# A change to a kernel

A Trainium2 kernel in raw Bass. Each change is traced through the code before it is run; then its result is given, and at the end why.

## The inputs

The reference program's inputs, by name, type and shape:

~~~text
x: float32 [32, 128, 256]
ctx_1024: float32 [32, 128, 256]
g_xattn: float32 [1]
g_ffn: float32 [1]
L0_xattn_Wi: float32 [256, 256]
L0_xattn_bi: float32 [256]
L0_xattn_Wg: float32 [256, 256]
L0_xattn_bg: float32 [256]
L0_xattn_A: float32 [256, 256]
L0_xattn_Bm: float32 [256, 256]
L0_xattn_Wo: float32 [256, 256]
L0_xattn_bo: float32 [256]
L0_xattn_decay: float32 [1, 16, 1]
L0_ffn_w_shared_in: float32 [256, 512]
L0_ffn_w_shared_out: float32 [256, 256]
L0_ffn_w1_shared: float32 [256, 512]
L0_ffn_w2: float32 [8, 256, 256]
L0_ffn_w_gate: float32 [256, 8]
L0_ffn_gate_bias: float32 [8]
~~~

## The kernel

This version passes the check below. Parts that the changes do not touch are left out, as marked.

~~~python
from contextlib import ExitStack
import concourse.bass as bass
from concourse import mybir
F32 = mybir.dt.float32
F32R = mybir.dt.float32r
F16 = mybir.dt.float16
ALU = mybir.AluOpType
ACT = mybir.ActivationFunctionType
AX_X = mybir.AxisListType.X
P = 128
B, S, D = 32, 128, 256
KC = D // P
BLOCKS = P // 32
HEADS = 16
E = 8
STEPS = 8
HALVES = 2
J = STEPS // HALVES
TOK = STEPS * B
TILES = S // STEPS
EPS = 1e-5
WARMUP = 6
PSCALE = 256.0
def gated_layer(nc, x, ctx_in, g_xattn, g_ffn, Wi, bi, Wg, bg, A, Bm, Wo, bo, decay,
                w_shared_in, w_shared_out, w1_shared, w2, w_gate, gate_bias, out):
    with ExitStack() as stack:
        def sb(name, shape, dt=F32):
            return stack.enter_context(nc.sbuf_tensor(name, shape, dt))
        def two(name, shape, dt=F32):
            return [sb(f"{name}{n}", shape, dt) for n in range(2)]
        def one(name, shape, dt=F32):
            return [sb(name, shape, dt)] * 2
        def sem(name):
            return stack.enter_context(nc.semaphore(name))
# ... lines 35 to 42 left out
        BmT = sb("BmT", [P, KC, D])
        split = {}
        for n in ("inp", "gate", "bm", "a", "wo", "so"):
            split[n] = (sb(f"{n}_hi", [P, KC, D], F32R), sb(f"{n}_lo", [P, KC, D], F32R))
        for n in ("sh", "w1"):
            split[n] = (sb(f"{n}_hi", [P, KC, 2 * D], F32R), sb(f"{n}_lo", [P, KC, 2 * D], F32R))
        split["w2"] = (sb("w2_hi", [P, KC, E, D], F32R), sb("w2_lo", [P, KC, E, D], F32R))
        wgate_s = sb("wgate_s", [P, KC, BLOCKS, 32], F32R)
        raw_w2 = [raw_sq[n] for n in ("Wi", "Wg", "Bm", "A")] + [WgT, BmT, sb("raw_w2", [P, KC, D]), raw_sq["Wo"]]
        a16 = (sb("a16_hi", [P, KC, D], F16), sb("a16_lo", [P, KC, D], F16))
        bm_bias = sb("bm_bias", [P, KC, TOK])
        ident = sb("ident", [P, P])
# ... lines 55 to 128 left out
        rec = [stack.enter_context(nc.psum_tensor(f"rec{n}", [P, KC, TOK], F32)) for n in range(2)]
        bank = [stack.enter_context(nc.psum_tensor(f"bank{n}", [P, 512], F32)) for n in range(6)]
# ... lines 131 to 137 left out
        setup_pe = sem("setup_pe")
        setup_dve = sem("setup_dve")
        setup_act = sem("setup_act")
        wide_hi = sem("wide_hi")
        wide_lo = sem("wide_lo")
# ... lines 143 to 149 left out
        gt_ready, inp_ready, cn_ready, cn_hi, cn_lo = (sem(n) for n in ("gt_ready", "inp_ready", "cn_ready", "cn_hi_ready", "cn_lo_ready"))
        bias_in = sem("bias_in")
        bm_done = sem("bm_done")
        ac_done = sem("ac_done")
# ... lines 154 to 178 left out
        BIASES = 16 * 2
        SMALL = 16 * 4
        B_TX, B_WO, B_SO, B_INP, B_GATE, B_T2, B_LG = 1, 4, 0, 2, 3, 0, 3
        B_SHA, B_SHB, B_W1A, B_W1B = 0, 1, 4, 5
        B_PAIR = [4, 1, 2, 4, 5, 3, 5, 1]
        def halves(ap):
            return ap.rearrange("p (s b j) -> p s b j", s=HALVES, b=B)
        def by_time(ap):
            return ap.rearrange("p b (j s) -> p s b j", s=HALVES)
        def step_of(t3, t):
            return t3[:, :, :].rearrange("p c (s b j) -> p c s b j", s=HALVES, b=B)[:, :, t % HALVES, :, t // HALVES]
        def flat(t3):
            return t3.rearrange("p a b -> p (a b)")
        class Static:
            static = True
            def n(self, m):
                return m + 1
            def steps(self, m, t):
                return STEPS * m + t
            def dma(self, m):
                return 16 * (m // 2 + 1)
            def pairs(self, m, n):
                return E * m + n + 1
            def context(self, m):
                return 16 * BLOCKS * (m // 2 + 1)
            def has(self, m):
                return 0 <= m < TILES
            def tile(self, m):
                return m
        class Looped:
            static = False
            def __init__(self, eng, reg):
                self.eng, self.reg, self.known = eng, reg, {}
            def kept(self, key, value):
                if key not in self.known:
                    self.known[key] = self.eng.snap(value)
                return self.known[key]
            def n(self, m):
                return self.kept(("n", m), self.reg * 2 + (m + 1))
            def steps(self, m, t):
                return self.kept(("steps", m, t), self.reg * (2 * STEPS) + (STEPS * m + t))
            def dma(self, m):
                return self.kept(("dma", m // 2), self.reg * 16 + 16 * (m // 2 + 1))
            def pairs(self, m, n):
                return self.kept(("pairs", m, n), self.reg * (2 * E) + (E * m + n + 1))
            def context(self, m):
                return self.kept(("context", m // 2), self.reg * (16 * BLOCKS) + 16 * BLOCKS * (m // 2 + 1))
            def has(self, m):
                return True
            def tile(self, m):
                return self.reg * 2 + m
        FIRST_FULL, LAST_FULL = 3, TILES - 4
        TAIL = range(LAST_FULL + 1, TILES + 3)
        def run(eng, iteration):
            for i in range(1, FIRST_FULL):
                iteration(i, Static())
            with eng.Fori(FIRST_FULL // 2, LAST_FULL // 2) as reg:
                k = Looped(eng, reg)
                iteration(1, k)
                iteration(2, k)
            for i in TAIL:
                iteration(i, Static())
        first = Static()
        block = stack.enter_context(nc.Block())
        @block.sync
        def _(sp):
            def part(t2):
                return t2[:, :].rearrange("(b j) e -> b j e", j=J)
            def load_x(m, k):
                sp.dma_start(x_sb[m % 2][:, :], x_tiles[k.tile(m)]).then_inc(x_in[m % 2], 16)
            def load_xr(i, k):
                sp.dma_start(xr_sb[i % 2][:, :], x_tiles[k.tile(i)]).then_inc(xr_in[i % 2], 16)
            def load_c(m, k):
                for i in range(BLOCKS):
                    sp.dma_start(c_sb[m % 2][32 * i:32 * (i + 1), :, :], c_tiles[k.tile(m), i]).then_inc(c_in[m % 2], 16)
            def square(n, w):
                sp.dma_start(raw_sq[n][:, :, :], w.rearrange("(k p) i -> p k i", p=P)).then_inc(load[n], 16)
# ... lines 256 to 285 left out
            def iteration(i, k):
# ... lines 287 to 298 left out
                if k.has(i - 3):
                    sp.wait_ge(pair_used[E - 1], k.n(i - 3))
                    sp.dma_start(o_tiles[k.tile(i - 3)], acc[(i - 3) % 2][:, :, :].rearrange("p s d -> p (s d)")).then_inc(out_done[(i - 3) % 2], 16)
# ... lines 302 to 305 left out
        def _(pe):
            def transposed(dst, src):
                for kr in range(KC):
                    for kc in range(KC):
                        last = pe.transpose(dst[:, kc * D + kr * P:kc * D + (kr + 1) * P],
                                            src[:, kr, kc * P:(kc + 1) * P], ident[:, :])
                return last
            def composed(dst, right):
                for kc in range(KC):
                    for mk in range(KC):
                        last = pe.matmul(dst[:, kc * D:(kc + 1) * D], raw_sq["Wi"][:, mk, kc * P:(kc + 1) * P],
                                         right[:, mk, :], start=(kc == 0 and mk == 0), stop=(mk == KC - 1),
                                         skip_group_check=True)
                return last
            def feature_product(dst, n, acts, start, col=0, done=None):
                w_hi, w_lo = split[n]
                a_hi, a_lo = acts
                first = start
# ... lines 324 to 332 left out
            def token_product(dst, w, acts, s, start):
                a_hi, a_lo = acts
                first = start
                for kc in range(KC):
                    for a, part in ((a_hi, 0), (a_hi, 1), (a_lo, 0)):
                        last = pe.matmul(dst, a[:, kc, s * P:(s + 1) * P], w(part, kc), start=first,
                                         stop=(kc == KC - 1 and a is a_lo), skip_group_check=True)
                        first = False
                return last
            def recurrence(i, t, k):
                if not k.has(i):
                    return
                o = step_of(rec[i % 2], t)
                pe.wait_ge(uh_ready[t], k.n(i))
                for oc in range(KC):
                    for kc in range(KC):
                        for w in a16:
                            pe.matmul(o[:, oc, :], w[:, kc, oc * P:(oc + 1) * P], u_hi[t % 2][:, kc, :],
                                      start=False, stop=False, skip_group_check=True)
                pe.wait_ge(ul_ready[t], k.n(i))
                for oc in range(KC):
                    for kc in range(KC):
                        last = pe.matmul(o[:, oc, :], a16[0][:, kc, oc * P:(oc + 1) * P], u_lo[t % 2][:, kc, :],
                                         start=False, stop=(kc == KC - 1), skip_group_check=True)
                last.then_inc(sum_done[t], 1)
            def pair(n, m, k):
                q, s = n // 2, n % 2
                if k.static and m == 0:
                    pe.wait_ge(w2_lo, 2 * q + 2)
                last = token_product(bank[B_PAIR[n]][:, :],
                                     lambda part, kc: split["w2"][part][:, kc, 2 * q:2 * q + 2, :].rearrange("p e c -> p (e c)"),
                                     hid_s[m % 2], s, True)
                last.then_inc(pair_done[n], 1)
            def kept_warm(n):
                for _ in range(n):
                    pe.matmul(bank[5][:, 0:P], ident[:, :], ident[:, :], start=True, stop=True)
            def x_transposed(a, k):
                if not k.has(a):
                    return
                if k.has(a - 3):
                    pe.wait_ge(hs_ready, k.n(a - 3))
                pe.wait_ge(xn1_ready, k.n(a))
                for s in range(HALVES):
                    for kc in range(KC):
                        last = pe.transpose(bank[B_TX][:, kc * TOK + s * P:kc * TOK + (s + 1) * P],
                                            xn1[a % 2][:, s, kc * P:(kc + 1) * P], ident[:, :])
                last.then_inc(tx_done, 1)
            def x1_transposed(c, k):
                if not k.has(c):
                    return
                if k.has(c - 1):
                    pe.wait_ge(acc_ready, k.n(c - 1))
                pe.wait_ge(xn2_ready, k.n(c))
                for s in range(HALVES):
                    for kc in range(KC):
                        last = pe.transpose(bank[B_T2][:, kc * TOK + s * P:kc * TOK + (s + 1) * P],
                                            xn2[c % 2][:, s, kc * P:(kc + 1) * P], ident[:, :])
                last.then_inc(t2_done, 1)
            def inp_product(a, k):
                if not k.has(a):
                    return
                if k.has(a - 4):
                    pe.wait_ge(pair_used[2], k.n(a - 4))
                pe.wait_ge(ret_hi, k.n(a))
                pe.wait_ge(ret_lo, k.n(a))
                feature_product(bank[B_INP], "inp", ret_s[a % 2], True).then_inc(inp_done, 1)
            def gate_product(a, k):
                if not k.has(a):
                    return
                if k.has(a - 4):
                    pe.wait_ge(pair_used[5], k.n(a - 4))
                feature_product(bank[B_GATE], "gate", ret_s[a % 2], True).then_inc(gate_done, 1)
            def addend_bm(a, k):
                if not k.has(a):
                    return
                pe.wait_ge(bias_in, k.n(a))
                rec_flat = flat(rec[a % 2][:, :, :])
                feature_product(rec_flat, "bm", ret_s[a % 2], False).then_inc(bm_done, 1)
            def addend_a(a, k):
                if not k.has(a):
                    return
                pe.wait_ge(cn_hi, k.n(a))
                pe.wait_ge(cn_lo, k.n(a))
                feature_product(flat(rec[a % 2][:, :, :]), "a", cn_s[a % 2], False).then_inc(ac_done, 1)
            pe.wait_ge(consts, 1)
            for n in range(WARMUP):
                at = slice((n * P) % (KC * TOK), (n * P) % (KC * TOK) + P)
                pe.matmul(flat(rec[0][:, :, :])[:, at], ident[:, :], ident[:, :], start=(n == 0),
                          stop=(n == WARMUP - 1), skip_group_check=True)
            pe.wait_ge(load["Wi"], 16)
            transposed(bank[3], raw_sq["Wi"]).then_inc(setup_pe, 1)
            pe.wait_ge(load["Wg"], 16)
            transposed(bank[4], raw_sq["Wg"]).then_inc(setup_pe, 1)
            pe.wait_ge(load["Bm"], 16)
            transposed(bank[5], raw_sq["Bm"]).then_inc(setup_pe, 1)
            x_transposed(0, first)
            pe.wait_ge(setup_act, 3)
            composed(flat(rec[1][:, :, :]), WgT).then_inc(setup_pe, 1)
            pe.wait_ge(setup_dve, 2)
            inp_product(0, first)
            pe.wait_ge(load["biases"], BIASES)
            pe.wait_ge(setup_act, 4)
            for n, m in enumerate((WgT, BmT)):
                for oc in range(KC):
                    for mk in range(KC):
                        last = pe.matmul(bank[4][:, n * KC + oc:n * KC + oc + 1], m[:, mk, oc * P:(oc + 1) * P],
                                         cols[:, mk:mk + 1], start=(n == 0 and oc == 0 and mk == 0),
                                         stop=(mk == KC - 1), skip_group_check=True)
            last.then_inc(setup_pe, 1)
            pe.wait_ge(setup_dve, 3)
            gate_product(0, first)
            pe.wait_ge(load["A"], 16)
            transposed(bank[5], raw_sq["A"]).then_inc(setup_pe, 1)
            composed(flat(rec[1][:, :, :]), BmT).then_inc(setup_pe, 1)
            x_transposed(1, first)
            pe.wait_ge(load["Wo"], 16)
            pe.wait_ge(setup_dve, 6)
            transposed(bank[4], raw_sq["Wo"]).then_inc(setup_pe, 1)
            pe.wait_ge(setup_dve, 8)
            addend_bm(0, first)
            addend_a(0, first)
            pe.wait_ge(setup_dve, 9)
            recurrence(0, 0, first)
            inp_product(1, first)
            recurrence(0, 1, first)
            gate_product(1, first)
            recurrence(0, 2, first)
            recurrence(0, 3, first)
            addend_bm(1, first)
            recurrence(0, 4, first)
            x_transposed(2, first)
            recurrence(0, 5, first)
            addend_a(1, first)
            recurrence(0, 6, first)
            recurrence(0, 7, first)
            inp_product(2, first)
            def iteration(i, k):
                a, c, d, e = i + 1, i - 1, i - 2, i - 3
                ahead = k.static and i == 1
                recurrence(i, 0, k)
                if ahead:
                    gate_product(a, k)
                else:
                    x_transposed(a, k)
                if k.has(e):
                    if k.has(d):
                        pe.wait_ge(lg_ready, k.n(d))
                    else:
                        pe.wait_ge(pair_used[5], k.n(e - 1))
                    pair(5, e, k)
                recurrence(i, 1, k)
                if k.has(c):
                    if k.has(d):
                        pe.wait_ge(sil_w_ready, k.n(d))
                    pe.wait_ge(st_hi, k.n(c))
                    pe.wait_ge(st_lo, k.n(c))
                    for s in range(HALVES):
                        last = token_product(bank[B_WO][:, s * D:(s + 1) * D],
                                             lambda part, kc: split["wo"][part][:, kc, :], st_s[c % 2], s, s == 0)
                    last.then_inc(wo_done, 1)
                if k.has(e):
                    if k.has(d):
                        pe.wait_ge(hid_ready, k.n(d))
                    else:
                        pe.wait_ge(pair_used[4], k.n(e))
                    pair(6, e, k)
                recurrence(i, 2, k)
                if ahead:
                    addend_bm(a, k)
                if k.has(d):
                    if k.static and d == 0:
                        pe.wait_ge(so_split, 1)
                    pe.wait_ge(hs_hi, k.n(d))
                    pe.wait_ge(hs_lo, k.n(d))
                    for s in range(HALVES):
                        last = token_product(bank[B_SO][:, s * D:(s + 1) * D],
                                             lambda part, kc: split["so"][part][:, kc, :], hs_s, s, s == 0)
                    last.then_inc(so_done, 1)
                if k.has(e):
# ... lines 512 to 529 left out
                if ahead:
                    addend_a(a, k)
                else:
                    addend_bm(a, k)
# ... lines 534 to 577 left out
                if not ahead:
                    addend_a(a, k)
                if k.has(c):
                    if k.has(d):
# ... lines 582 to 592 left out
        def _(act):
            def tanh_step(i, t, k):
                if k.has(i):
                    if t == 0 and k.has(i - 2):
                        act.wait_ge(st_lo, k.n(i - 2))
                    act.wait_ge(sum_done[t], k.n(i))
                    act.activation(step_of(state[i % 2], t), step_of(rec[i % 2], t), ACT.Tanh,
                                   scale=1.0 / PSCALE).then_inc(st_ready[t], 1)
            def context_squares(a, k):
                if not k.has(a):
                    return
                act.wait_ge(turned, k.n(a))
                if k.has(a - 1):
                    act.wait_ge(r_ready, k.n(a - 1))
                    act.copy(c2[a % 2][:, :, :, 0], r[(a - 1) % 2][:, :, :, STEPS])
                for kc in range(KC):
                    last = act.activation(c2[a % 2][:, kc, :, 1:STEPS + 1],
                                          c_turned[:, :, :].rearrange("p (t k) b -> p k b t", k=KC)[:, kc], ACT.Square)
                last.then_inc(c2_ready, 1)
            def bias_set(a, k):
                if not k.has(a):
                    return
                if k.static and a == 0:
                    act.wait_ge(setup_dve, 6)
                if k.static and a == 1:
                    act.wait_ge(setup_dve, 8)
                if k.has(a - 2):
                    act.wait_ge(st_ready[STEPS - 1], k.n(a - 2))
                act.copy(flat(rec[a % 2][:, :, :]), flat(bm_bias[:, :, :])).then_inc(bias_in, 1)
            def ret_high(a, k):
                if not k.has(a):
                    return
                act.wait_ge(ret_ready, k.n(a))
                if k.has(a - 1):
                    act.wait_ge(bm_done, k.n(a - 1))
                act.copy(flat(ret_s[a % 2][0][:, :, :]), flat(ret[a % 2][:, :, :])).then_inc(ret_hi, 1)
            def inp_biased(a, k):
                if not k.has(a):
                    return
                act.wait_ge(inp_done, k.n(a))
                if k.has(a - 1):
                    act.wait_ge(cn_ready, k.n(a - 1))
                for kc in range(KC):
                    last = act.activation(inp[a % 2][:, kc, :], bank[B_INP][:, kc * TOK:(kc + 1) * TOK],
                                          ACT.Identity, bias=cols[:, kc:kc + 1])
                last.then_inc(inp_ready, 1)
            def gate_tanh(a, k):
                if not k.has(a):
                    return
                act.wait_ge(gate_done, k.n(a))
                if k.has(a - 2):
                    act.wait_ge(uh_ready[STEPS - 1], k.n(a - 2))
                for kc in range(KC):
                    last = act.activation(gt[a % 2][:, kc, :], bank[B_GATE][:, kc * TOK:(kc + 1) * TOK],
                                          ACT.Tanh, bias=half_gate_bias[:, kc:kc + 1], scale=0.5)
                last.then_inc(gt_ready, 1)
            def cn_high(a, k):
                if not k.has(a):
                    return
                act.wait_ge(cn_ready, k.n(a))
                if k.has(a - 1):
                    act.wait_ge(ac_done, k.n(a - 1))
                act.copy(flat(cn_s[a % 2][0][:, :, :]), flat(cn[a % 2][:, :, :])).then_inc(cn_hi, 1)
            def x_normalised(f, k):
                if not k.has(f):
                    return
                act.wait_ge(ln1_shift, k.n(f))
                if k.has(f - 1):
                    act.wait_ge(tx_done, k.n(f - 1))
                for s in range(HALVES):
                    last = act.activation(xn1[f % 2][:, s, :], x_sb[f % 2][:, s * D:(s + 1) * D], ACT.Identity,
                                          bias=nr1[f % 2][:, s:s + 1], scale=rs1[f % 2][:, s:s + 1])
                last.then_inc(xn1_ready, 1)
            def x1_normalised(c, k):
                if not k.has(c):
                    return
                act.wait_ge(ln2_shift, k.n(c))
                if k.has(c - 1):
                    act.wait_ge(t2_done, k.n(c - 1))
                for s in range(HALVES):
                    last = act.activation(xn2[c % 2][:, s, :], x1[c % 2][:, s, :], ACT.Identity,
                                          bias=nr2[c % 2][:, s:s + 1], scale=rs2[c % 2][:, s:s + 1])
                last.then_inc(xn2_ready, 1)
            def w2_high(e):
                act.wait_ge(load["w2"], 16 * E)
                act.copy(split["w2"][0][:, :, e, :], raw_w2[e][:, :, :]).then_inc(ffn2_hi, 1)
            act.wait_ge(consts, 1)
            act.activation(tgf[:, :], minus_half[:, 0:1], ACT.Silu).then_inc(setup_act, 1)
            x_normalised(0, first)
            context_squares(0, first)
            act.wait_ge(setup_pe, 1)
            act.copy(flat(split["inp"][0][:, :, :]), bank[3][:, :]).then_inc(setup_act, 1)
            act.wait_ge(setup_pe, 2)
            act.copy(flat(WgT[:, :, :]), bank[4][:, :]).then_inc(setup_act, 1)
            act.wait_ge(setup_pe, 3)
            act.mul(flat(BmT[:, :, :]), bank[5][:, :], PSCALE).then_inc(setup_act, 1)
            ret_high(0, first)
            act.wait_ge(setup_pe, 4)
            act.copy(flat(split["gate"][0][:, :, :]), flat(rec[1][:, :, :])).then_inc(setup_act, 1)
            x_normalised(1, first)
            act.wait_ge(load["biases"], BIASES)
            inp_biased(0, first)
            bias_set(0, first)
            act.wait_ge(setup_dve, 5)
            gate_tanh(0, first)
            act.wait_ge(setup_pe, 6)
            act.mul(flat(split["a"][0][:, :, :]), bank[5][:, :], -0.5 * PSCALE).then_inc(setup_act, 1)
            act.mul(flat(a16[0][:, :, :]), bank[5][:, :], 0.5 * PSCALE).then_inc(setup_act, 1)
            cn_high(0, first)
            act.wait_ge(setup_pe, 7)
            act.copy(flat(split["bm"][0][:, :, :]), flat(rec[1][:, :, :])).then_inc(setup_act, 1)
            context_squares(1, first)
            bias_set(1, first)
            ret_high(1, first)
            act.wait_ge(load["small"], SMALL)
            act.activation(tgx[:, :], gx[:, :], ACT.Tanh)
            act.wait_ge(setup_act, 1)
            act.activation(tgf[:, :], gf[:, :], ACT.Tanh).then_inc(setup_act, 1)
            tanh_step(0, 0, first)
            act.wait_ge(load["sh"], 16)
            act.copy(flat(split["sh"][0][:, :, :]), flat(raw_wide["sh"][:, :, :])).then_inc(wide_hi, 1)
            tanh_step(0, 1, first)
            inp_biased(1, first)
            tanh_step(0, 2, first)
            gate_tanh(1, first)
            tanh_step(0, 3, first)
            cn_high(1, first)
            x_normalised(2, first)
            tanh_step(0, 4, first)
            context_squares(2, first)
            act.wait_ge(load["wgate"], 16)
            act.wait_ge(setup_dve, 1)
            act.copy(wgate_s[:, :, :, 0:E], raw_wgate[:, :, :].unsqueeze(2).to_broadcast([P, KC, BLOCKS, E])).then_inc(wide_hi, 1)
            tanh_step(0, 5, first)
            act.wait_ge(load["w1"], 16)
            act.copy(flat(split["w1"][0][:, :, :]), flat(raw_wide["w1"][:, :, :])).then_inc(wide_hi, 1)
            tanh_step(0, 6, first)
            ret_high(2, first)
            act.wait_ge(setup_pe, 8)
            act.wait_ge(setup_act, 9)
            act.mul(flat(split["wo"][0][:, :, :]), bank[4][:, :], tgx[:, 0:1]).then_inc(setup_act, 1)
            tanh_step(0, 7, first)
            act.wait_ge(load["so"], 16)
            act.mul(flat(split["so"][0][:, :, :]), flat(raw_sq["so"][:, :, :]), tgf[:, 0:1]).then_inc(ffn2_hi, 1)
            w2_high(0)
            def iteration(i, k):
                a, c, d, f = i + 1, i - 1, i - 2, i + 2
                ahead = k.static and i == 1
                if k.has(c):
                    if k.has(c - 1):
                        act.wait_ge(wo_done, k.n(c - 1))
                    act.wait_ge(st_ready[STEPS - 1], k.n(c))
                    act.copy(flat(st_s[c % 2][0][:, :, :]), flat(state[c % 2][:, :, :])).then_inc(st_hi, 1)
                tanh_step(i, 0, k)
                if ahead:
                    inp_biased(a, k)
                if k.has(d):
                    act.wait_ge(w1_done, k.n(d))
                    if k.has(i - 3):
                        act.wait_ge(hid_ready, k.n(i - 3))
                    act.activation(flat(sil_w[:, :, :]), bank[B_W1A][:, :], ACT.Silu).then_inc(sil_w_ready, 1)
                    if k.has(i - 3):
                        act.wait_ge(so_done, k.n(i - 3))
                    act.wait_ge(hs_ready, k.n(d))
                    act.copy(flat(hs_s[0][:, :, :]), flat(hs[:, :, :])).then_inc(hs_hi, 1)
                tanh_step(i, 1, k)
                if ahead:
                    gate_tanh(a, k)
                else:
                    context_squares(a, k)
                bias_set(a, k)
                if k.has(d):
                    act.wait_ge(hid_ready, k.n(d))
                    if k.has(d - 2):
                        act.wait_ge(pair_done[E - 1], k.n(d - 2))
                    act.copy(flat(hid_s[d % 2][0][:, :, :]), flat(hid[:, :, :])).then_inc(hid_hi, 1)
                if ahead:
                    w2_high(1)
                tanh_step(i, 2, k)
                if ahead:
                    cn_high(a, k)
                if not ahead:
                    ret_high(a, k)
                if k.has(d):
                    act.wait_ge(ld_ready, k.n(d))
                    if k.has(d - 1):
# ... lines 779 to 805 left out
                tanh_step(i, 6, k)
                x_normalised(f, k)
                if ahead:
                    w2_high(6)
# ... lines 810 to 819 left out
        def _(dve):
            def low(n, whole, hi, signal):
                dve.tensor_tensor(n, whole, hi.bitcast(F32), ALU.subtract).then_inc(signal, 1)
            def gated_state(i, t, k):
                if not k.has(i):
                    return
                m, t_next = (i, t + 1) if t + 1 < STEPS else (i + 1, 0)
                if not k.has(m):
                    return
                p = t_next % 2
                old, gate = step_of(state[i % 2], t), step_of(gt[m % 2], t_next)
                if t_next == 0:
                    dve.wait_ge(gt_ready, k.n(m))
                dve.wait_ge(st_ready[t], k.n(i))
                dve.scalar_tensor_tensor(out=u_hi[p][:, :, :], in0=gate, scalar=1.0, in1=old,
                                         op0=ALU.add, op1=ALU.mult).then_inc(uh_ready[t_next], 1)
                dve.scalar_tensor_tensor(out=u_full[p][:, :, :], in0=gate, scalar=1.0, in1=old,
                                         op0=ALU.add, op1=ALU.mult).then_inc(uf_ready, 1)
                dve.wait_ge(uf_ready, k.steps(m, t_next))
                dve.tensor_tensor(u_lo[p][:, :, :], u_full[p][:, :, :], u_hi[p][:, :, :],
                                  ALU.subtract).then_inc(ul_ready[t_next], 1)
# ... lines 841 to 854 left out
            def context_turned(a, k):
                if not k.has(a):
                    return
                if k.has(a - 1):
                    dve.wait_ge(c2_ready, k.n(a - 1))
                dve.wait_ge(c_in[a % 2], k.context(a))
                dve.transpose(flat(c_turned[:, :, :]), flat(c_sb[a % 2][:, :, :])).then_inc(turned, 1)
            def scanned(a, k):
                if not k.has(a):
                    return
                dve.wait_ge(c2_ready, k.n(a))
                dve.tensor_tensor_scan(r[a % 2][:, :, :, :].rearrange("p c b t -> p (c b t)"),
                                       dmask[:, :, :, :].rearrange("p c b t -> p (c b t)"),
                                       c2[a % 2][:, :, :, :].rearrange("p c b t -> p (c b t)"),
                                       0.0, ALU.mult, ALU.add).then_inc(r_ready, 1)
            def retained(a, k):
                if not k.has(a):
                    return
                dve.wait_ge(r_ready, k.n(a))
                dve.wait_ge(tx_done, k.n(a))
                if k.has(a - 1):
                    dve.wait_ge(ret_hi, k.n(a - 1))
                for kc in range(KC):
                    last = dve.tensor_tensor(halves(ret[a % 2][:, kc, :]), halves(bank[B_TX][:, kc * TOK:(kc + 1) * TOK]),
                                             by_time(r[a % 2][:, kc, :, 1:STEPS + 1]), ALU.mult)
                last.then_inc(ret_ready, 1)
            def ret_low(a, k):
                if not k.has(a):
                    return
                dve.wait_ge(ret_hi, k.n(a))
                dve.wait_ge(ret_ready, k.n(a))
                if k.has(a - 1):
                    dve.wait_ge(bm_done, k.n(a - 1))
                low(flat(ret_s[a % 2][1][:, :, :]), flat(ret[a % 2][:, :, :]), flat(ret_s[a % 2][0][:, :, :]), ret_lo)
            def blend(a, k):
                if not k.has(a):
                    return
                dve.wait_ge(inp_ready, k.n(a))
                dve.wait_ge(gt_ready, k.n(a))
                if k.has(a - 1):
                    dve.wait_ge(cn_hi, k.n(a - 1))
                    dve.wait_ge(cn_lo, k.n(a - 1))
                dve.scalar_tensor_tensor(out=flat(cn[a % 2][:, :, :]), in0=flat(gt[a % 2][:, :, :]), scalar=-1.0,
                                         in1=flat(inp[a % 2][:, :, :]), op0=ALU.add, op1=ALU.mult).then_inc(cn_ready, 1)
            def cn_low(a):
                dve.wait_ge(cn_hi, first.n(a))
                if a > 0:
                    dve.wait_ge(ac_done, first.n(a - 1))
                dve.wait_ge(cn_ready, first.n(a))
                low(flat(cn_s[a % 2][1][:, :, :]), flat(cn[a % 2][:, :, :]), flat(cn_s[a % 2][0][:, :, :]), cn_lo)
            def projected(c, k):
                if not k.has(c):
                    return
                dve.wait_ge(wo_done, k.n(c))
                dve.wait_ge(xr_ready, k.n(c))
                dve.tensor_tensor(x1[c % 2][:, :, :].rearrange("p s d -> p (s d)"), bank[B_WO][:, :],
                                  xr_sb[c % 2][:, :], ALU.add).then_inc(x1_ready, 1)
            def x_stats(f, k):
                if not k.has(f):
                    return
                dve.wait_ge(x_in[f % 2], k.dma(f))
                for s in range(HALVES):
                    last = dve.bn_stats(st1[f % 2][:, s, :], x_sb[f % 2][:, s * D:(s + 1) * D])
                last.then_inc(ln1_stats, 1)
            def x_aggregate(f, k):
                if not k.has(f):
                    return
                for s in range(HALVES):
                    last = dve.bn_aggr(mv1[f % 2][:, s, :], st1[f % 2][:, s, :])
                last.then_inc(ln1_aggr, 1)
            def x_variance(f, k):
                if not k.has(f):
                    return
                dve.wait_ge(ln1_aggr, k.n(f))
                dve.tensor_scalar(ve1[f % 2][:, :], mv1[f % 2][:, :, 1], EPS, None, ALU.add)
                dve.tensor_scalar(nm1[f % 2][:, :], mv1[f % 2][:, :, 0], -1.0, None, ALU.mult).then_inc(ln1_var, 1)
            def first_moments(f):
                x_stats(f, first)
                dve.wait_ge(ln1_stats, first.n(f))
                x_aggregate(f, first)
                x_variance(f, first)
            dve.memset(c2[0][:, :, :, 0], 0.0)
            dve.memset(wgate_s[:, :, :, :].bitcast(F32), 0.0)
            dve.memset(dmask[:, :, :, 0], 0.0)
            dve.memset(u_lo[0][:, :, :], 0.0).then_inc(ul_ready[0], 1)
            dve.memset(u_hi[0][:, :, :], 0.0).then_inc(uh_ready[0], 1)
            first_moments(0)
            context_turned(0, first)
            dve.wait_ge(load["decay"], 16 * KC)
            for kc in range(KC):
                last = dve.tensor_copy(dmask[:, kc, :, 1:STEPS + 1],
                                       dec_cols[:, kc:kc + 1].unsqueeze(2).to_broadcast([P, B, STEPS]))
            last.then_inc(setup_dve, 1)
            dve.wait_ge(setup_dve, 1)
            scanned(0, first)
            retained(0, first)
            dve.wait_ge(setup_act, 2)
            low(flat(split["inp"][1][:, :, :]), bank[3][:, :], flat(split["inp"][0][:, :, :]), setup_dve)
            ret_low(0, first)
            first_moments(1)
            dve.wait_ge(setup_act, 5)
            low(flat(split["gate"][1][:, :, :]), flat(rec[1][:, :, :]), flat(split["gate"][0][:, :, :]), setup_dve)
            dve.wait_ge(load["biases"], BIASES)
            dve.wait_ge(setup_pe, 5)
            dve.tensor_tensor(half_gate_bias[:, :], bank[4][:, 0:KC], cols[:, KC:2 * KC], ALU.add).then_inc(setup_dve, 1)
            dve.wait_ge(setup_dve, 4)
            dve.tensor_scalar(half_gate_bias[:, :], half_gate_bias[:, :], 0.5, None, ALU.mult).then_inc(setup_dve, 1)
            dve.tensor_copy(bm_bias[:, :, :], bank[4][:, KC:2 * KC].unsqueeze(2).to_broadcast([P, KC, TOK])).then_inc(setup_dve, 1)
            context_turned(1, first)
            blend(0, first)
            dve.wait_ge(setup_act, 7)
            dve.scalar_tensor_tensor(out=flat(split["a"][1][:, :, :]), in0=bank[5][:, :], scalar=-0.5 * PSCALE,
                                     in1=flat(split["a"][0][:, :, :]).bitcast(F32),
                                     op0=ALU.mult, op1=ALU.subtract).then_inc(setup_dve, 1)
            cn_low(0)
            dve.wait_ge(setup_act, 8)
            low(flat(split["bm"][1][:, :, :]), flat(rec[1][:, :, :]), flat(split["bm"][0][:, :, :]), setup_dve)
            dve.scalar_tensor_tensor(out=flat(a16[1][:, :, :]), in0=bank[5][:, :], scalar=0.5 * PSCALE,
                                     in1=flat(a16[0][:, :, :]), op0=ALU.mult, op1=ALU.subtract).then_inc(setup_dve, 1)
            scanned(1, first)
            retained(1, first)
            ret_low(1, first)
            gated_state(0, 0, first)
            dve.wait_ge(setup_act, 9)
            dve.tensor_scalar(tgbo[:, :], bo_all[:, :], tgx[:, 0:1], None, ALU.mult).then_inc(setup_dve, 1)
            for e in range(E):
                dve.memset(tri[:, e, e:E], 0.0)
                if e > 0:
                    last = dve.memset(tri[:, e, 0:e], 1.0)
            last.then_inc(setup_dve, 1)
            gated_state(0, 1, first)
            first_moments(2)
            gated_state(0, 2, first)
            context_turned(2, first)
            blend(1, first)
            gated_state(0, 3, first)
            cn_low(1)
            gated_state(0, 4, first)
            scanned(2, first)
            gated_state(0, 5, first)
            retained(2, first)
            gated_state(0, 6, first)
            ret_low(2, first)
            dve.wait_ge(setup_act, 10)
            dve.scalar_tensor_tensor(out=flat(split["wo"][1][:, :, :]), in0=bank[4][:, :], scalar=tgx[:, 0:1],
                                     in1=flat(split["wo"][0][:, :, :]).bitcast(F32),
                                     op0=ALU.mult, op1=ALU.subtract).then_inc(setup_dve, 1)
            gated_state(0, 7, first)
            dve.wait_ge(ffn2_hi, 1)
            dve.scalar_tensor_tensor(out=flat(split["so"][1][:, :, :]), in0=flat(raw_sq["so"][:, :, :]), scalar=tgf[:, 0:1],
                                     in1=flat(split["so"][0][:, :, :]).bitcast(F32),
                                     op0=ALU.mult, op1=ALU.subtract).then_inc(so_split, 1)
            def iteration(i, k):
                a, c, d, e, f = i + 1, i - 1, i - 2, i - 3, i + 2
                ahead = k.static and i == 1
                sparse = k.static and i <= 2
                early = k.static and i == 2
                gated_state(i, 0, k)
                if k.has(d):
                    dve.wait_ge(sil_w_ready, k.n(d))
                    if k.has(d - 1):
                        dve.wait_ge(hid_hi, k.n(d - 1))
                        dve.wait_ge(hid_lo, k.n(d - 1))
                    dve.tensor_tensor(flat(hid[:, :, :]), bank[B_W1B][:, :], flat(sil_w[:, :, :]),
                                      ALU.mult).then_inc(hid_ready, 1)
                if not ahead:
                    context_turned(a, k)
                gated_state(i, 1, k)
                if ahead:
                    blend(a, k)
                if not ahead:
                    scanned(a, k)
                if not ahead:
                    retained(a, k)
                if early:
                    gated_state(i, 2, k)
                    projected(c, k)
                if k.has(d):
                    dve.wait_ge(lg_ready, k.n(d))
                    dve.tensor_reduce(lmax[:, :], lg[:, :, :], AX_X, ALU.max).then_inc(lmax_ready, 1)
                if k.has(d):
                    if k.has(d - 1):
                        dve.wait_ge(beat_ready, k.n(d - 1))
                    mine = lg[:, :, :].unsqueeze(3).to_broadcast([P, HALVES, E, E])
                    others = lg[:, :, :].unsqueeze(2).to_broadcast([P, HALVES, E, E])
                    dve.tensor_tensor(more[:, :, :, :], others, mine, ALU.is_gt)
                    dve.tensor_tensor(same[:, :, :, :], others, mine, ALU.is_equal).then_inc(same_ready, 1)
                add_pair(5, e, k)
                if k.has(d):
                    dve.wait_ge(lmax_ready, k.n(d))
# ... lines 1045 to 1113 left out
                if k.has(c):
                    dve.wait_ge(xn2_hi, k.n(c))
                    if k.has(c - 1):
                        dve.wait_ge(w1_done, k.n(c - 1))
                    low(flat(xn2_s[c % 2][1][:, :, :]), bank[B_T2][:, :], flat(xn2_s[c % 2][0][:, :, :]), xn2_lo)
                x_variance(f, k)
                add_pair(1, d, k)
                gated_state(i, 6, k)
                add_pair(2, d, k)
                add_pair(3, d, k)
                gated_state(i, 7, k)
                add_pair(4, d, k)
                if k.has(c):
                    dve.wait_ge(lg_done, k.n(c))
                    product = bank[B_LG][:, 0:TOK].rearrange("p (s g q) -> p s g q", s=HALVES, g=BLOCKS)
                    for g in range(BLOCKS):
                        last = dve.transpose(lg_t[32 * g:32 * (g + 1), :, :], product[32 * g:32 * (g + 1), :, g, :])
                    last.then_inc(lg_t_ready, 1)
                    dve.wait_ge(lg_t_ready, k.n(c))
                    dve.tensor_tensor(lg_b[:, :, :], lg_t[:, :, 0:E],
                                      gb_all[:, :].unsqueeze(1).to_broadcast([P, HALVES, E]), ALU.add).then_inc(lg_b_ready, 1)
                    dve.wait_ge(lg_b_ready, k.n(c))
                    dve.tensor_tensor(lg[:, :, :], lg_t[:, :, E:2 * E], lg_b[:, :, :], ALU.add).then_inc(lg_ready, 1)
                if k.has(c):
                    dve.wait_ge(sil_s_ready, k.n(c))
                    if k.has(c - 1):
                        dve.wait_ge(hs_hi, k.n(c - 1))
                        dve.wait_ge(hs_lo, k.n(c - 1))
                    dve.tensor_tensor(flat(hs[:, :, :]), bank[B_SHB][:, :], flat(sil_s[:, :, :]),
                                      ALU.mult).then_inc(hs_ready, 1)
            run(dve, iteration)
        @block.gpsimd
        def _(pool):
            pool.memset(minus_half[:, :], -0.5)
            pool.memset(ident[:, :], 0.0).then_inc(zeros_pool := sem("zeros_pool"), 1)
            pool.wait_ge(zeros_pool, 1)
            pool.affine_select(out=ident[:, :], in_=ident[:, :], compare_op=ALU.not_equal, fill=1.0, base=0,
                               pattern=[[-1, P]], channel_multiplier=1).then_inc(consts, 1)
            def low(n, whole, hi, signal):
                pool.tensor_tensor(n, whole, hi.bitcast(F32), ALU.subtract).then_inc(signal, 1)
            def x_rstd(f, k):
                if not k.has(f):
                    return
                pool.wait_ge(ln1_var, k.n(f))
                pool.tensor_tensor(rs1[f % 2][:, :], ve1[f % 2][:, :], minus_half[:, :], ALU.pow).then_inc(ln1_rstd, 1)
                pool.wait_ge(ln1_rstd, k.n(f))
                pool.tensor_tensor(nr1[f % 2][:, :], nm1[f % 2][:, :], rs1[f % 2][:, :], ALU.mult).then_inc(ln1_shift, 1)
            def residual(i, k):
                if not k.has(i):
                    return
                pool.wait_ge(xr_in[i % 2], k.dma(i))
                for s in range(HALVES):
                    last = pool.tensor_tensor(xr_sb[i % 2][:, s * D:(s + 1) * D], xr_sb[i % 2][:, s * D:(s + 1) * D],
                                              tgbo[:, :], ALU.add)
                last.then_inc(xr_ready, 1)
            def w2_low(e):
                pool.wait_ge(ffn2_hi, e + 2)
                low(split["w2"][1][:, :, e, :], raw_w2[e][:, :, :], split["w2"][0][:, :, e, :], w2_lo)
            with nc.allow_non_contiguous_dma(reason="small vectors"):
                for kc in range(KC):
                    pool.dma_start(dec_cols[:, kc:kc + 1],
                                 decay[0, kc * HEADS // KC:(kc + 1) * HEADS // KC, :].unsqueeze(1).to_broadcast([HEADS // KC, D // HEADS, 1])).then_inc(load["decay"], 16)
            x_rstd(0, first)
            with nc.allow_non_contiguous_dma(reason="small vectors"):
                pool.dma_start(cols[:, 0:KC], bi.rearrange("(k p) -> p k", p=P)).then_inc(load["biases"], 16)
                pool.dma_start(cols[:, KC:2 * KC], bg.rearrange("(k p) -> p k", p=P)).then_inc(load["biases"], 16)
            x_rstd(1, first)
            pool.wait_ge(wide_hi, 1)
            low(flat(split["sh"][1][:, :, :]), flat(raw_wide["sh"][:, :, :]), flat(split["sh"][0][:, :, :]), wide_lo)
            x_rstd(2, first)
            pool.wait_ge(wide_hi, 2)
            low(wgate_s[:, :, :, E:2 * E], raw_wgate[:, :, :].unsqueeze(2).to_broadcast([P, KC, BLOCKS, E]),
                wgate_s[:, :, :, 0:E], wide_lo)
            pool.wait_ge(setup_dve, 10)
            residual(0, first)
            pool.wait_ge(wide_hi, 3)
            low(flat(split["w1"][1][:, :, :]), flat(raw_wide["w1"][:, :, :]), flat(split["w1"][0][:, :, :]), wide_lo)
            def cn_low(a, k):
                if not k.has(a):
                    return
                pool.wait_ge(cn_hi, k.n(a))
                if k.has(a - 1):
                    pool.wait_ge(ac_done, k.n(a - 1))
                low(flat(cn_s[a % 2][1][:, :, :]), flat(cn[a % 2][:, :, :]), flat(cn_s[a % 2][0][:, :, :]), cn_lo)
            def iteration(i, k):
                a, c, d, f = i + 1, i - 1, i - 2, i + 2
                ahead = k.static and i == 1
                if k.has(c):
                    pool.wait_ge(st_hi, k.n(c))
                    if k.has(c - 1):
                        pool.wait_ge(wo_done, k.n(c - 1))
                    low(flat(st_s[c % 2][1][:, :, :]), flat(state[c % 2][:, :, :]), flat(st_s[c % 2][0][:, :, :]), st_lo)
                if k.has(d):
                    pool.wait_ge(hs_hi, k.n(d))
                    if k.has(d - 1):
                        pool.wait_ge(so_done, k.n(d - 1))
                    low(flat(hs_s[1][:, :, :]), flat(hs[:, :, :]), flat(hs_s[0][:, :, :]), hs_lo)
                    pool.wait_ge(hid_hi, k.n(d))
                    if k.has(d - 2):
                        pool.wait_ge(pair_done[E - 1], k.n(d - 2))
                    low(flat(hid_s[d % 2][1][:, :, :]), flat(hid[:, :, :]), flat(hid_s[d % 2][0][:, :, :]), hid_lo)
                if k.has(d):
                    if k.static and d == 0:
                        pool.wait_ge(setup_dve, 11)
                    pool.wait_ge(same_ready, k.n(d))
                    pool.tensor_tensor(same_l[:, :, :, :].rearrange("p s e f -> p s (e f)"),
                                       same[:, :, :, :].rearrange("p s e f -> p s (e f)"),
                                       tri[:, :, :].rearrange("p e f -> p (e f)").unsqueeze(1).to_broadcast([P, HALVES, E * E]),
                                       ALU.mult).then_inc(samel_ready, 1)
                    pool.wait_ge(samel_ready, k.n(d))
                    pool.tensor_tensor(beat[:, :, :, :].rearrange("p s e f -> p (s e f)"),
                                       more[:, :, :, :].rearrange("p s e f -> p (s e f)"),
                                       same_l[:, :, :, :].rearrange("p s e f -> p (s e f)"), ALU.add).then_inc(beat_ready, 1)
                    if k.has(d - 1):
                        pool.wait_ge(picked_ready, k.n(d - 1))
                    pool.wait_ge(beat_ready, k.n(d))
                    b8 = beat[:, :, :, :].rearrange("p s e f -> p (s e) f")
                    pool.tensor_tensor(b4[:, :, :], b8[:, :, 0:4], b8[:, :, 4:8], ALU.add).then_inc(b4_ready, 1)
                    pool.wait_ge(b4_ready, k.n(d))
                    pool.tensor_tensor(b2[:, :, :], b4[:, :, 0:2], b4[:, :, 2:4], ALU.add).then_inc(b2_ready, 1)
                    pool.wait_ge(b2_ready, k.n(d))
                    pool.tensor_tensor(flat(rank[:, :, :]), b2[:, :, 0], b2[:, :, 1], ALU.add).then_inc(rank_ready, 1)
                if ahead:
                    w2_low(0)
                    cn_low(a, k)
                if k.has(c):
                    pool.wait_ge(ln2_var, k.n(c))
                    pool.tensor_tensor(rs2[c % 2][:, :], ve2[c % 2][:, :], minus_half[:, :], ALU.pow).then_inc(ln2_rstd, 1)
# ... lines 1242 to 1249 left out
                if not ahead:
                    cn_low(a, k)
                x_rstd(f, k)
                residual(i, k)
                if ahead:
                    w2_low(5)
            run(pool, iteration)
_INS = ["x", "ctx_1024", "g_xattn", "g_ffn", "L0_xattn_Wi", "L0_xattn_bi", "L0_xattn_Wg", "L0_xattn_bg", "L0_xattn_A",
        "L0_xattn_Bm", "L0_xattn_Wo", "L0_xattn_bo", "L0_xattn_decay", "L0_ffn_w_shared_in", "L0_ffn_w_shared_out",
        "L0_ffn_w1_shared", "L0_ffn_w2", "L0_ffn_w_gate", "L0_ffn_gate_bias"]
_OUTS = [((B, S, D), "float32")]
def kernel(**inputs):
# ... lines 1262 to 1267 left out
    for name in _INS:
        a = _np.ascontiguousarray(inputs[name])
        arrays[f"in_{name}_dram"] = a
        args.append(nc.dram_tensor(f"in_{name}_dram", a.shape, _mybir.dt.from_np(a.dtype), kind="ExternalInput").ap())
    for i, (shape, dtype) in enumerate(_OUTS):
        dt = _mybir.dt.from_np(_np.dtype(dtype))
        args.append(nc.dram_tensor(f"out_{i}_dram", shape, dt, kind="ExternalOutput").ap())
# ... lines 1275 to 1278 left out
~~~

## The check

Each version is built for the chip and then run in the instruction-level simulator with its race detector on. The run must end, and the outputs must be finite and agree with the reference within bounds. A version can fail by a data race, a semaphore race, a deadlock, NaN or inf, wrong values, a read of memory that it has not written, or a refusal by the build. The simulator fills memory that was never written with NaN and refuses most reads of bytes that still belong to an earlier tile.

## Change 1, to the kernel above

~~~diff
--- before.py
+++ after.py
@@ -448,9 +448,11 @@
             pe.wait_ge(load["Wo"], 16)
             pe.wait_ge(setup_dve, 6)
             transposed(bank[4], raw_sq["Wo"]).then_inc(setup_pe, 1)
+            pe.wait_ge(bias_in, 1)
+            pe.wait_ge(setup_dve, 7)
+            addend_a(0, first)
             pe.wait_ge(setup_dve, 8)
             addend_bm(0, first)
-            addend_a(0, first)
             pe.wait_ge(setup_dve, 9)
             recurrence(0, 0, first)
             inp_product(1, first)
@@ -697,11 +699,11 @@
             gate_tanh(0, first)
             act.wait_ge(setup_pe, 6)
             act.mul(flat(split["a"][0][:, :, :]), bank[5][:, :], -0.5 * PSCALE).then_inc(setup_act, 1)
-            act.mul(flat(a16[0][:, :, :]), bank[5][:, :], 0.5 * PSCALE).then_inc(setup_act, 1)
             cn_high(0, first)
             act.wait_ge(setup_pe, 7)
             act.copy(flat(split["bm"][0][:, :, :]), flat(rec[1][:, :, :])).then_inc(setup_act, 1)
             context_squares(1, first)
+            act.mul(flat(a16[0][:, :, :]), bank[5][:, :], 0.5 * PSCALE).then_inc(setup_act, 1)
             bias_set(1, first)
             ret_high(1, first)
             act.wait_ge(load["small"], SMALL)
@@ -716,8 +718,8 @@
             tanh_step(0, 2, first)
             gate_tanh(1, first)
             tanh_step(0, 3, first)
+            x_normalised(2, first)
             cn_high(1, first)
-            x_normalised(2, first)
             tanh_step(0, 4, first)
             context_squares(2, first)
             act.wait_ge(load["wgate"], 16)
@@ -962,19 +964,21 @@
             dve.tensor_copy(bm_bias[:, :, :], bank[4][:, KC:2 * KC].unsqueeze(2).to_broadcast([P, KC, TOK])).then_inc(setup_dve, 1)
             context_turned(1, first)
             blend(0, first)
-            dve.wait_ge(setup_act, 7)
+            dve.wait_ge(setup_act, 6)
             dve.scalar_tensor_tensor(out=flat(split["a"][1][:, :, :]), in0=bank[5][:, :], scalar=-0.5 * PSCALE,
                                      in1=flat(split["a"][0][:, :, :]).bitcast(F32),
                                      op0=ALU.mult, op1=ALU.subtract).then_inc(setup_dve, 1)
             cn_low(0)
+            dve.wait_ge(setup_act, 7)
+            low(flat(split["bm"][1][:, :, :]), flat(rec[1][:, :, :]), flat(split["bm"][0][:, :, :]), setup_dve)
+            scanned(1, first)
+            retained(1, first)
             dve.wait_ge(setup_act, 8)
-            low(flat(split["bm"][1][:, :, :]), flat(rec[1][:, :, :]), flat(split["bm"][0][:, :, :]), setup_dve)
             dve.scalar_tensor_tensor(out=flat(a16[1][:, :, :]), in0=bank[5][:, :], scalar=0.5 * PSCALE,
                                      in1=flat(a16[0][:, :, :]), op0=ALU.mult, op1=ALU.subtract).then_inc(setup_dve, 1)
-            scanned(1, first)
-            retained(1, first)
             ret_low(1, first)
             gated_state(0, 0, first)
+            first_moments(2)
             dve.wait_ge(setup_act, 9)
             dve.tensor_scalar(tgbo[:, :], bo_all[:, :], tgx[:, 0:1], None, ALU.mult).then_inc(setup_dve, 1)
             for e in range(E):
@@ -983,7 +987,6 @@
                     last = dve.memset(tri[:, e, 0:e], 1.0)
             last.then_inc(setup_dve, 1)
             gated_state(0, 1, first)
-            first_moments(2)
             gated_state(0, 2, first)
             context_turned(2, first)
             blend(1, first)
@@ -1178,9 +1181,9 @@
                 pool.dma_start(cols[:, 0:KC], bi.rearrange("(k p) -> p k", p=P)).then_inc(load["biases"], 16)
                 pool.dma_start(cols[:, KC:2 * KC], bg.rearrange("(k p) -> p k", p=P)).then_inc(load["biases"], 16)
             x_rstd(1, first)
+            x_rstd(2, first)
             pool.wait_ge(wide_hi, 1)
             low(flat(split["sh"][1][:, :, :]), flat(raw_wide["sh"][:, :, :]), flat(split["sh"][0][:, :, :]), wide_lo)
-            x_rstd(2, first)
             pool.wait_ge(wide_hi, 2)
             low(wgate_s[:, :, :, E:2 * E], raw_wgate[:, :, :].unsqueeze(2).to_broadcast([P, KC, BLOCKS, E]),
                 wgate_s[:, :, :, 0:E], wide_lo)
~~~

### Trace

1. Hunks in order.
- PE setup: `addend_a(0)` moves ahead of `addend_bm(0)`, behind new waits `bias_in>=1`, `setup_dve>=7`. Touches `rec[0]`, `split["a"]`, `cn_s[0]`.
- ACT: the `a16[0]` mul (reads `bank[5]`) moves after `context_squares(1)`; renumbers `setup_act`.
- ACT: `x_normalised(2)` before `cn_high(1)`.
- DVE: `setup_act` waits become 6, 7, 8; the `a16[1]` op moves after `retained(1)`; `first_moments(2)` moves after `gated_state(0,0)`.
- DVE: old `first_moments(2)` removed.
- Pool: `x_rstd(2)` before `wait_ge(wide_hi, 1)`.

2. New `setup_act` counts: 1 Silu, 2 inp hi, 3 WgT, 4 BmT, 5 gate hi, 6 a hi, 7 bm hi, 8 `a16[0]`, 9 `tgf`, 10 wo hi. DVE waits 6 for `split["a"][0]`, 7 for `split["bm"][0]`, 8 for `a16[0]`. Each names its producer. Later waits 9 and 10 keep their meaning.

3. `setup_dve` counts: 1 dmask, 2 inp lo, 3 gate lo, 4 and 5 half bias, 6 `bm_bias`, 7 a lo, 8 bm lo, 9 `a16[1]`, 10 `tgbo`, 11 `tri`, 12 wo lo. The order is unchanged. PE's wait for 9 covers `a16[1]`, and `a16[0]` through `setup_act>=8`.

4. Can ACT and DVE meet on `bank[5]`? The Trainium skill, "PSUM — Partial Sum Buffer", says two engines on one bank and quadrant collide, reads against reads included. Chain: ACT a-hi mul (setup_act 6), then DVE a lo, waiting 6 (setup_dve 7). The ACT `a16[0]` mul follows `context_squares(1)`, whose waits are `turned>=2` and `r_ready>=1`. `context_turned(1)` precedes a lo on DVE, so it does not order them. Before it, `cn_high(0)` waits `cn_ready>=1` from `blend(0)`, also before a lo. `setup_pe>=7` is `composed(rec[1], BmT)`, which has no wait on setup_dve 7. So DVE's a-lo read and ACT's `a16[0]` read of `bank[5]` have no semaphore between them.

5. Timing of that pair: after `blend(0)` DVE issues a lo as soon as setup_act is at 6, whose mul is earlier than `cn_high(0)` on ACT. ACT meanwhile runs `cn_high(0)`, the 512-column bm copy, a copy and two Squares, then the mul. Actual overlap is unlikely, but the order is not enforced. Both are reads, so no value is corrupted absent a collision. In the old code a lo waited 7, after both ACT reads; the `a16[1]` read waited 8. The old code kept all four reads ordered. The new code loses one edge. The Trainium skill does not say whether the race detector treats a read-read bank pair as a conflict; the check lists a PSUM bank conflict among data races.

6. `rec[0]` order. Writers: warmup matmuls, then `bias_set(0)` copy, then accumulation. New `pe.wait_ge(bias_in, 1)` orders the ACT seed before `addend_a(0)`. The warmup: first `start` clears the bank bits, n=0..3 cover columns 0..511 and set them, so `start=False` accumulates onto the seed. Adding a before bm only changes the order of sums. `addend_a` waits `cn_hi`, `cn_lo` 1 itself; `setup_dve>=7` covers both `split["a"]` halves. Closed. The body of `feature_product` is partly left out.

7. `ac_done` 1 now fires before `bm_done` 1. `ret_high(1)` and `ret_low(1)` wait `bm_done>=1` directly. `cn_high(1)` waits `ac_done>=1`. `tanh_step(0,0)` waits `sum_done`, from matmuls issued after both. No reader relied on ac implying bm: `inp_product(1)` waits `ret_hi`, `ret_lo` 2.

8. Deadlock? PE before `addend_a(0)`: needs `bias_in` 1 (ACT, needs setup_dve 6), setup_dve 7, `cn_lo` 1 (needs `cn_hi` 1). All depend on setup_pe ≤ 6. DVE `scanned(1)` needs `c2_ready` 2 from `context_squares(1)`, `retained(1)` needs `tx_done` 2 from `x_transposed(1)`, issued earlier. Wait 8 needs only ACT's mul, after setup_pe 7. `ret_low(1)` needs `ret_hi` 2: `bias_set(1)` waits setup_dve 8, `ret_high(1)` waits `ret_ready` 2, `bm_done` 1; PE gives that after setup_dve 8. No cycle.

9. `first_moments(2)` earlier: writes `st1[0]`, `mv1[0]`, `ve1[0]`, `nm1[0]`, last read by pool `x_rstd(0)`, ordered through `x_normalised(0)`, `tx_done` 1, `retained(0)`. It waits `x_in[0]>=32`; the load of tile 2 is in left-out lines.

10. Pool `x_rstd(2)` overwrites `rs1[0]`, `nr1[0]`, read by `x_normalised(0)`; `ln1_var>=3` follows `retained(0)`, closing it. It needs DVE past `gated_state(0,0)`, which needs nothing from pool after `x_rstd(1)`. `ln1_var` 3 against `x_rstd(1)`'s wait for 2: `retained(1)` precedes it via `xn1_ready` 2, which follows `ln1_shift` 2.

11. `x_normalised(2)` waits `ln1_shift` 3, `tx_done` 2; both reachable before `tanh_step(0,3)` ends. It writes `xn1[0]`, read by transposes 0 and possibly 1, covered by `tx_done>=2`. `cn_high(1)` is merely delayed; `cn_low(1)` waits `cn_hi` 2.

12. Weighing: counts, seeds and cycles close. The one opened gap is step 4: DVE's `in0=bank[5]` after `wait_ge(setup_act, 6)` against ACT's moved `a16[0]` mul, unordered on every schedule in happens-before terms. It should be reported as a PSUM bank conflict; a pass follows only if read-read pairs are not flagged.

Verdict before the run: it fails with a data race (chance of passing: 42 in 100).

### Result

The version failed with a data race.

~~~text
PsumBankConflict: PSUM bank conflict (core 0): Activation READ(bank5) and the earlier DVE READ(bank5) both use PSUM bank 7, partitions 0-31, and nothing orders them: the earlier instruction is DVE instruction #32 and engine Activation is only synchronized with DVE instructions through #31.
Prior Instruction I-3548 : DVE TensorScalarPtr wait:S[setup_act]>=6 out=[dt.float32r@a_lo_set:[[512, 128], [1, 512]]] in=[dt.float32@bank5_set:[[512, 128], [1, 512]], -128, dt.float32@a_hi_set:[[512, 128], [1, 512]]] op0=AluOpType.mult reverse0=False op1=AluOpType.subtract reverse1=False apply_transpose=False is_tensor_scalar_addr=False is_scalar_tensor_tensor=True is_tensor_tensor_scan=False negate_second_output=False  update:S[setup_dve]++1
Current Instruction I-2944 : ACT Activation out=[dt.float16@a16_hi_set:[[512, 128], [1, 512]]] in=[dt.float32@bank5_set:[[512, 128], [1, 512]], 0, 128, 0] func=ActivationFunctionType.Identity  update:S[setup_act]++1
~~~

## Trying a fix

Step 4 found this fault. PSUM bank 7 is `bank[5]`; Activation I-2944 is the moved `a16[0]` mul, DVE instruction #32 (I-3548) is the `split["a"][1]` read, and Activation's knowledge ends at #31. ACT must wait for `setup_dve` 7.

~~~diff
--- before.py
+++ after.py
@@ -704,4 +704,5 @@
             act.copy(flat(split["bm"][0][:, :, :]), flat(rec[1][:, :, :])).then_inc(setup_act, 1)
             context_squares(1, first)
+            act.wait_ge(setup_dve, 7)
             act.mul(flat(a16[0][:, :, :]), bank[5][:, :], 0.5 * PSCALE).then_inc(setup_act, 1)
             bias_set(1, first)
~~~

`setup_dve` reaches 7 when the a-low read completes, so both ACT and DVE use `bank[5]` in a fixed order; the later `a16[1]` read already waits for `setup_act` 8. That a-low read needs only `setup_act` 6 and `blend(0)`, both supplied by earlier ACT work, so no cycle appears. No count changes. A second fault hidden in the left-out loads or in the moved moments remains a modest risk. Chance of passing: 88 in 100.

The patched version passed the check.

The run confirms that the added wait orders the pair and that the moved lines pass with it; the patched version was not run on a chip, and no run tested the other hunks alone. The patch cures the fault: the `a16[0]` mul keeps its moved place in ACT's queue and can no longer overlap DVE's a-low read. The forecast's "needs only" is false: `context_turned(1, first)`, ahead in DVE's queue, also waits for the `c_in[1]` loads.

## Why change 1 failed

The rule that decides the case comes from the Trainium skill, "PSUM — Partial Sum Buffer": two engines on one bank and quadrant collide, reads against reads included. Before the change, the `a16[0]` mul gave `setup_act` its seventh increment, and DVE's `wait_ge(setup_act, 7)` held its a-low read behind both ACT reads.

A run on a chip would go wrong if the two reads overlapped: the same page reports a collision error and wrong data for the readers; whether they overlap in time on a chip is not run.

The trace in hindsight. Step 4 decided it. The counts of steps 2 and 3 recount correctly. Step 11's "possibly 1" rests on a left-out allocation: `x_transposed(1)` reads `xn1[1 % 2]`, which is the same buffer as `xn1[0]` only if `xn1` was made with `one`; `tx_done>=2` covers both cases. The result settles the doubt of steps 5 and 12: the detector flags a read against a read on one bank. Step 5's "Actual overlap is unlikely" was a guess, not run. Step 5 is false in "the check lists a PSUM bank conflict among data races": the check as printed names a data race and no bank conflict. Step 9 is false in saying that all four of its buffers were last read by Pool: `x_rstd` reads `ve1` and `nm1`, while `st1` and `mv1` are read by DVE's own `x_aggregate` and `x_variance`. Step 6 rested on `feature_product` and step 9 on the left-out load of tile 2; the patched version keeps both moves and passes. No second fault showed.

To carry over. When a PSUM access moves along one engine's queue, or a wait that ordered it changes its count, list every access to the same bank and quadrant by other engines and check that each pair, read against read included, still has a semaphore chain between them.
